# EdgeConv layer: normalised features, linear map, maximum over each node's edges

A Trainium2 kernel in raw Bass, and a series of changes to it. Each change is traced through the code, then its result is given.

The Vector engine takes row statistics, the Scalar engine normalises, and TensorE transposes and multiplies, so that `near_table` in HBM holds one mapped row per node. The Vector engine then sorts each node's edges: one edge per node and source tile is served by one-hot matmuls in 49 × 4 dense rounds, and the remaining ones ("losers") are gathered by Pool into `rows`, six slots of four steps. `chain_step` folds those rows into the two halves of `maxima`, which SP stores block by block into `running[0]` to `running[2]`; `finals` gathers each node's last row into `rowsF`, which is joined with the dense result and with `base`. `schedule()` fixes at build time where the chain steps stand among the other Vector pieces, and hand-written semaphores order the engines. If `flags` give a nonzero `disorder`, Pool runs `edge_by_edge`, which walks every edge instead.

## The inputs

The reference program's inputs, by name, type and shape:

~~~text
x: float32 [6250, 128]
src: int32 [206250]
dst: int32 [206250]
L0_gnn_W: float32 [128, 256]
L0_gnn_b: float32 [128]
~~~

## The kernel

This version passes the check below. Parts that the changes do not touch are left out, as marked.

~~~python
from contextlib import ExitStack
import concourse.bass as bass
from concourse import mybir
P = 128
F32 = mybir.dt.float32
BF16 = mybir.dt.bfloat16
I32 = mybir.dt.int32
I16 = mybir.dt.int16
U32 = mybir.dt.uint32
ALU = mybir.AluOpType
ACT = mybir.ActivationFunctionType
AX = mybir.AxisListType
EPS = 1e-5
LOW = -(2.0 ** 126)
GROUP = 4
STEPS = 8
GATHERS = 4
SLOTS = 6
FLYING = 2
KS = 64
KM = 48
SPAN = 1792
PARTS = ((0, 12, 160), (12, 49, 408))
OHS = 4
CHUNK = 481
CUT, CUT_CAP, CUT_LOW = 36, 304, 128
FINALS_AT = ((440, 0), (456, 1), (472, 2), (500, 3), (512, 4), (524, 5), (536, 6), (548, 7), (560, 8))
UNITS = ((0, 4), (4, 7), (7, 10), (10, 13))
PAD = 8190
IS_LOSER = 8192
J_AT = 14
SHIFT_AT = 20
def stages(h):
    a, z, _ = PARTS[h]
    return ((z - a) * KS - 1).bit_length()
def signed(v):
    return v - (1 << 32) if v >= 1 << 31 else v
FLAG_PIECES, WORD_PIECES, TREE_PIECES = 6, 5, 6
EARLY_TREES = 4
def schedule():
    pieces = [("lists", 7.4)] + [("check", 2.0)] * 3
    for i in range(21):
        pieces += [("sort", 1.6)]
    pieces += [("tiles", 2.4)] + [("flags", 1.9)] * FLAG_PIECES + [("words", 3.9)] * WORD_PIECES
    trees = 0
    for i in range(stages(1)):
        pieces += [("move", 3.8), ("move", 2.7)]
        if i >= stages(1) - EARLY_TREES:
            pieces += [("tree", 0.6)] * TREE_PIECES
            trees += 1
    pieces += [("list", 4.0), ("verdict", 3.0)]
    while trees < EARLY_TREES + 2:
        pieces += [("tree", 0.6)] * TREE_PIECES
        trees += 1
    for t in range(49):
        pieces += [("round", 1.85)] * 4
        if trees < 25:
            pieces += [("tree", 0.6)] * TREE_PIECES
            trees += 1
    first, total = PARTS[0][2], PARTS[0][2] + PARTS[1][2]
    now, issue, n, landed, steps = 0.0, 0.0, 0, [], []
    done, listed = [], None
    for k, (name, cost) in enumerate(pieces):
        now += cost
        here = []
        if name == "list":
            listed = now
        while n < total and len(here) < 4:
            if n % GATHERS == 0 and len(landed) <= n:
                b = n // GATHERS
                if n == first:
                    if listed is None:
                        break
                    issue = max(issue, listed)
                issue = max(issue, done[(b - SLOTS) * GATHERS + GATHERS - 1] + 0.2 if b >= SLOTS else 0.0)
                issue += GATHERS * (1.3 if name == "round" else 1.62)
                landed += [issue + 3.0] * GATHERS
            if landed[n] > now:
                break
            now += 0.4 if here else 0.22
            done.append(now)
            here.append(n)
            n += 1
        steps.append(here)
    return [name for name, _ in pieces], steps, list(range(n, total)), first, total
def edgeconv(nc, x, src, dst, W, b, out):
    nodes, D = x.shape
    edges = src.shape[0]
    tiles = -(-nodes // P)
    wide = tiles + 1
    full = nodes // P
    rest = nodes - full * P
    lastp = nodes // tiles
    lastj = nodes - lastp * tiles
    hop = -(-edges // (4 * P))
    WIN = SPAN + hop + 1
    chk_p = 125
    chk_w = edges // chk_p
    CT = sum(c for _, _, c in PARTS)
    spans = [(a, min(a + GROUP, tiles)) for a in range(0, tiles, GROUP)]
    groups = len(spans)
    chunks = [(a, min(a + 8, full)) for a in range(0, full, 8)]
    halves = [(0, 24), (24, tiles)]
    batches = [(a, min(a + 2, tiles)) for a in range(0, tiles, 2)]
    rounds = len(UNITS)
    names, served, rest_steps, first_steps, all_steps = schedule()
    first_blocks, all_blocks = first_steps // STEPS, all_steps // STEPS
    assert D == P and tiles == 49 and rest and 0 < lastj <= CUT and lastp == P - 1
    assert chk_p * chk_w == edges and (4 * P - 1) * hop < edges and UNITS[-1][1] * CHUNK >= nodes
    near_table = nc.dram_tensor("near_table", (tiles * P, D), F32, kind="Internal").ap()
    kept = (PARTS[0][2], CUT_CAP, STEPS + PARTS[1][2] - CUT_LOW)
    running = [nc.dram_tensor(f"running_max{h}", (P * c, D), F32, kind="Internal").ap() for h, c in enumerate(kept)]
    src_pad = nc.dram_tensor("src_pad", (edges + KS,), I32, kind="Internal").ap()
    winners = nc.dram_tensor("winners", (tiles, tiles * P), BF16, kind="Internal").ap()
    turned = nc.dram_tensor("turned", (tiles * P,), F32, kind="Internal").ap()
    running_by_part = [r.rearrange("(p t) d -> p t d", p=P) for r in running]
    near_tiles = near_table.rearrange("(j p) d -> p j d", p=P)
    x_tiles = x[0:full * P, :].rearrange("(j p) d -> p j d", p=P)
    x_rows = x[0:lastp * tiles, :].rearrange("(p j) d -> p j d", j=tiles)
    out_rows = out[0:lastp * tiles, :].rearrange("(p j) d -> p j d", j=tiles)
    most = lastp // 16 * 16
    with ExitStack() as ctx:
        def sb(name, shape, dt):
            return ctx.enter_context(nc.sbuf_tensor(name, shape, dt))
        def sem(name):
            return ctx.enter_context(nc.semaphore(name))
        near = sb("near", [P, tiles, 3, D], BF16)
        acc = sb("acc", [P, tiles * P], F32)
        base = sb("base", [P, tiles, D], F32)
        ohs = sb("ohs", [P, (OHS - 1) * tiles * P // 2], F32)
        hT = sb("hT", [P, tiles * P], F32)
        rows = sb("rows", [P, SLOTS * GATHERS, D], F32)
        maxima = sb("maxima", [P, 2, STEPS, D], F32)
        sorts_mem = sb("sorts_mem", [P, 2, KS, wide], I16)
        S0, S1 = sorts_mem[:, 0, :, :], sorts_mem[:, 1, :, :]
        k2 = sb("k2", [P, KM, wide], I16)
        M = sb("M", [P, tiles, wide], BF16)
# ... lines 138 to 196 left out
        L = ohs[:, 2304:2304 + tiles * KS].bitcast(I32).rearrange("p (j k) -> p j k", k=KS)
# ... lines 198 to 209 left out
        ps = ctx.enter_context(nc.psum_tensor("ps", [P, 8 * 512], F32))
        def bank(i):
            return ps[:, i * 512:(i + 1) * 512]
        def run_at(n):
            return maxima[:, n // STEPS % 2, n % STEPS, :]
# ... lines 215 to 287 left out
        def by_dve(t):
            return t % 4 == 3
        def act_count(t):
            return sum(not by_dve(i) for i in range(t))
        def homes(i):
            if i < first_blocks:
                return [(0, i * STEPS)]
            n = (i - first_blocks) * STEPS
            return [(1, n)] * (n < CUT_CAP) + [(2, 0)] * (n == 0) + [(2, n - CUT_LOW + STEPS)] * (n >= CUT_LOW)
        def stores_until(i):
            return sum(len(homes(c)) for c in range(i % 2, i + 1, 2))
        def is_step(n):
            return n not in (first_steps - 1, all_steps - 1)
        def gathers_of(b):
            return sum(is_step(n) for c in range(b % SLOTS, b + 1, SLOTS) for n in range(c * GATHERS, (c + 1) * GATHERS))
        @block.sync
        def _(sp):
# ... lines 305 to 311 left out
            sp.wait_ge(x_pad_set, 1)
            sp.dma_start(x_nat[0:rest, full, :], x[full * P:nodes, :]).then_inc(x_in[len(chunks)], 16)
            sp.wait_ge(win_in, 16)
            sp.wait_ge(chk_pad_set, 1)
            sp.dma_start(chk_i[0:chk_p, 0:chk_w], dst.rearrange("(p t) -> p t", t=chk_w)).then_inc(chk_in, 16)
            with nc.allow_non_contiguous_dma(reason="the first edge of the next row"):
                sp.dma_start(chk_i[0:chk_p - 1, chk_w:chk_w + 1],
                             bass.AP(dst.tensor, dst.offset + chk_w, [[chk_w, chk_p - 1], [1, 1]])).then_inc(chk_in, 16)
            sp.wait_ge(base_pad_set, 1)
            sp.dma_start(base[0:most, :, :], x_rows[0:most, :, :]).then_inc(xs_in, 16)
            sp.dma_start(base[most:lastp, :, :], x_rows[most:lastp, :, :]).then_inc(xs_in, 16)
            sp.dma_start(base[lastp:P, 0:lastj, :], x[lastp * tiles:nodes, :][None, :, :]).then_inc(xs_in, 16)
            for g, (a, z) in enumerate(spans):
                sp.wait_ge(near_ready, g + 1)
                sp.dma_start(near_tiles[:, a:z, :], x_nat[:, a:z, :]).then_inc(near_out, 16)
            stored = [0]
            def winners_store(b):
                a, z = batches[b]
                sp.wait_ge(m_ready, b + 1)
                if b >= 4 and stored[0] < b - 3:
                    sp.wait_ge(m_out[b % 4], 16 * (b // 4))
                    stored[0] = b - 3
                with nc.allow_non_contiguous_dma(reason="49 columns of every partition"):
                    sp.dma_start(winners[a:z, :].rearrange("t (p j) -> p t j", j=tiles),
                                 M[:, a:z, 0:tiles]).then_inc(m_out[b % 4], 16)
            def load(t):
                b = t // 2
                if t >= OHS:
                    sp.wait_ge(oh_used, t - OHS + 1)
                if stored[0] <= b:
                    for c in range(stored[0], b + 1):
                        sp.wait_ge(m_out[c % 4], 16 * (c // 4 + 1))
                    stored[0] = b + 1
                sp.dma_start(oh[t % OHS], winners[t:t + 1, :].to_broadcast([P, tiles * P])).then_inc(oh_in[t % OHS], 16)
            def maxima_store(i):
                sp.wait_ge(chain, (i + 1) * STEPS - (i == all_blocks - 1))
                for h, n in homes(i):
                    sp.dma_start(running_by_part[h][:, n:n + STEPS, :],
                                 maxima[:, i % 2, :, :]).then_inc(maxima_out[i % 2], 16)
            tree_pieces, rounds_done = 0, 0
            for k, name in enumerate(names):
# ... lines 353 to 373 left out
            for g, (a, z) in enumerate(spans):
                sp.wait_ge(final_ready, g + 1)
                sp.dma_start(out_rows[0:most, a:z, :], rowsF[0:most, a:z, :]).then_inc(out_done, 16)
                sp.dma_start(out_rows[most:lastp, a:z, :], rowsF[most:lastp, a:z, :]).then_inc(out_done, 16)
                if a < lastj:
                    z = min(z, lastj)
                    sp.dma_start(out[lastp * tiles + a:lastp * tiles + z, :][None, :, :],
                                 rowsF[lastp:P, a:z, :]).then_inc(out_done, 16)
            sp.wait_ge(out_done, 16 * (2 * groups + sum(a < lastj for a, _ in spans)))
        @block.scalar
        def _(act):
            act.dma_start(w_sb[:, :], W).then_inc(w_in, 16)
            act.dma_start(bias[:, :].rearrange("p (c d) -> p c d", d=D),
                          bass.AP(b.tensor, b.offset, [[0, 1], [0, GROUP], [1, D]])).then_inc(bias_in, 16)
            act.dma_start(src_pad[0:edges].rearrange("(p t) -> p t", t=chk_w),
                          src.rearrange("(p t) -> p t", t=chk_w)).then_inc(pad_in, 16)
# ... lines 390 to 393 left out
            def deviations(h):
                at = slice(*halves[h])
                act.wait_ge(var_ready, h + 1)
                nc.scalar.activation(std[:, at], var[:, at], ACT.Sqrt, bias=eps[:, 0:1]).then_inc(std_ready, 1)
            def normalise(g):
                act.wait_ge(rstd_ready, 1 if spans[g][1] <= halves[0][1] else 2)
                if g >= 2:
                    act.wait_ge(xT_made, g - 1)
                for j in range(*spans[g]):
                    last = nc.scalar.activation(xn[:, g % 2, j - spans[g][0], :], x_nat[:, j, :], ACT.Identity,
                                                bias=shift[:, j:j + 1], scale=rstd[:, j:j + 1])
                last.then_inc(xn_ready, 1)
            def relu(g):
                a, z = spans[g]
                act.wait_ge(xT_made, g + 1)
                nc.scalar.activation(hT[:, a * P:z * P], bank(g % 2)[:, 0:(z - a) * P], ACT.Relu).then_inc(hT_ready, 1)
            def near_copy(g):
                a, z = spans[g]
                act.wait_ge(near_made, g + 1)
                nc.scalar.copy(x_nat[:, a:z, :].rearrange("p j d -> p (j d)"),
                               bank(2 + g % 2)[:, 0:(z - a) * D]).then_inc(near_ready, 1)
# ... lines 415 to 424 left out
            def part(g, k, made, ready):
                a, z = spans[g]
                act.wait_ge(made, g + 1)
                nc.scalar.activation(near[:, a:z, k, :], bank(4 + g % 3)[:, 0:(z - a) * D].rearrange("p (j d) -> p j d", d=D),
                                     ACT.Identity, bias=row_low[:, 0:1] if k == 0 else 0.0,
                                     scale=is_row[:, 0:1]).then_inc(ready, 1)
# ... lines 431 to 440 left out
            def distances(g):
                if g == 0:
                    act.wait_ge(k2_ready, 1)
                if g >= 2:
                    act.wait_ge(y_free, g - 1)
                a, z = batches[g]
                for t in range(a, z):
                    nc.scalar.activation(y[g % 2][:, t - a, :, :], k2[:, :, :], ACT.Abs,
                                         bias=off[:, t:t + 1]).then_inc(y_made, 1)
            def one_hot(t):
                if by_dve(t):
                    return
                act.wait_ge(oh_in[t % OHS], 16 * (t // OHS + 1))
                nc.scalar.activation(oh[t % OHS], oh[t % OHS], ACT.Abs, bias=neg_l[:, 0:1]).then_inc(oh_abs, 1)
                act.wait_ge(oh_abs, act_count(t) + 1)
                nc.scalar.activation(oh[t % OHS], oh[t % OHS], ACT.Relu, bias=1.0, scale=-1.0).then_inc(oh_ready, 1)
# ... lines 457 to 462 left out
        def edge_by_edge(pool):
            HALF = P // 2
            LOAD = 1024
            near_T = near[:, :, :, :].rearrange("p j a d -> p (j a d)").bitcast(F32)[:, 0:tiles * P]
            x_again = near_T.rearrange("p (j d) -> p j d", d=D)
            best_T = acc
            edge_src = ohs[0:1, 0:LOAD].bitcast(I32)
            edge_dst = ohs[0:1, LOAD:2 * LOAD].bitcast(I32)
            some = ohs[:, 2 * LOAD:2 * LOAD + tiles]
            of_src, of_dst, larger = (spare[:, i:i + 1] for i in range(3))
            nc.gpsimd.memset(best_T[:, :], LOW)
            nc.gpsimd.memset(rowsF[:, :, :], LOW)
            nc.gpsimd.memset(end_row[:, :], 0)
            with pool.Fori(0, 2 * tiles) as i:
                with nc.allow_non_contiguous_dma(reason="a transpose that only unsorted edges need"):
                    nc.gpsimd.dma_start(near_T[:, bass.ds(i * HALF, HALF)],
                                        near_table[bass.ds(i * HALF, HALF), :].rearrange("n d -> d n")).then_inc(turned_in, 16)
                pool.wait_ge(turned_in, i * 16 + 16)
                pool.sem_inc(loop_turn, 1)
            def chunk(at, n, so_far):
                nc.gpsimd.dma_start(edge_src[:, 0:n], src[bass.ds(at, n)][None, :]).then_inc(edges_in, 16)
                nc.gpsimd.dma_start(edge_dst[:, 0:n], dst[bass.ds(at, n)][None, :]).then_inc(edges_in, 16)
                pool.wait_ge(edges_in, so_far)
                pool.sem_inc(loop_turn, 1)
                with pool.Fori(0, n) as e:
                    s = pool.value_load(edge_src[:, bass.ds(e, 1)], min_val=0, max_val=nodes - 1)
                    d = pool.value_load(edge_dst[:, bass.ds(e, 1)], min_val=0, max_val=nodes - 1)
                    pool.drain()
                    nc.gpsimd.tensor_copy(of_src, near_T[:, bass.ds(s, 1)])
                    nc.gpsimd.tensor_copy(of_dst, best_T[:, bass.ds(d, 1)])
                    pool.drain()
                    nc.gpsimd.tensor_scalar(larger, of_dst, of_src, None, ALU.max)
                    pool.drain()
                    nc.gpsimd.tensor_copy(best_T[:, bass.ds(d, 1)], larger)
            with pool.Fori(0, edges // LOAD) as c:
                chunk(c * LOAD, LOAD, c * 32 + 32)
            if edges % LOAD:
                chunk(edges // LOAD * LOAD, edges % LOAD, (edges // LOAD + 1) * 32)
            pool.drain()
            nc.gpsimd.tensor_scalar(near_T, best_T[:, :], LOW / 2, None, ALU.is_gt)
            pool.drain()
            nc.gpsimd.dma_start(turned[None, :], near_T[0:1, :]).then_inc(turned_out, 16)
            pool.wait_ge(turned_out, 16)
            nc.gpsimd.tensor_tensor(best_T[:, :], best_T[:, :], near_T, ALU.mult)
            nc.gpsimd.dma_start(some, turned.rearrange("(p j) -> p j", j=tiles)).then_inc(turned_out, 16)
            pool.drain()
            pool.wait_ge(turned_out, 32)
            nc.gpsimd.memset(x_again[:, :, :], 0.0)
            pool.drain()
            nc.gpsimd.dma_start(x_again[0:most, :, :], x_rows[0:most, :, :]).then_inc(turned_out, 16)
            nc.gpsimd.dma_start(x_again[most:lastp, :, :], x_rows[most:lastp, :, :]).then_inc(turned_out, 16)
            nc.gpsimd.dma_start(x_again[lastp:P, 0:lastj, :], x[lastp * tiles:nodes, :][None, :, :]).then_inc(turned_out, 16)
            pool.wait_ge(turned_out, 80)
            by_node = some[:, :, None].to_broadcast([P, tiles, D])
            nc.gpsimd.tensor_tensor(base[:, :, :], base[:, :, :], x_again[:, :, :], ALU.subtract)
            pool.drain()
            nc.gpsimd.tensor_tensor(base[:, :, :], base[:, :, :], by_node, ALU.mult)
            pool.drain()
            nc.gpsimd.tensor_tensor(base[:, :, :], base[:, :, :], x_again[:, :, :], ALU.add)
            pool.drain()
        @block.gpsimd
        def _(pool):
# ... lines 525 to 531 left out
            pool.wait_ge(begin_ready, 1)
            nc.gpsimd.indirect_dma_start(win_i, None, dst[:, None],
                                         bass.IndirectOffsetOnAxis(begin_i[:, 0:1], 0)).then_inc(win_in, 16)
            pool.wait_ge(pad_in, 32)
            for h, (a, z, _) in enumerate(PARTS):
                pool.wait_ge(starts_ready, h + 1)
                for j in range(a, z):
                    nc.gpsimd.indirect_dma_start(L[:, j, :], None, src_pad[:, None],
                                                 bass.IndirectOffsetOnAxis(start_i[:, j:j + 1], 0)).then_inc(list_in[h], 16)
            def finals(g):
                a, z = spans[g]
                for j in range(a, z):
                    h = 0 if j < PARTS[0][1] else 1 if j < CUT else 2
                    nc.gpsimd.indirect_dma_start(
                        rowsF[:, j, :], None, running[h][:, :],
                        bass.IndirectOffsetOnAxis(end_row[:, j:j + 1], 0)).then_inc(final_in[g], 16)
            def stored(blocks):
                for i in (blocks - 1, blocks - 2):
                    pool.wait_ge(maxima_out[i % 2], 16 * stores_until(i))
            pool.wait_ge(near_out, 16 * groups)
            for b in range(all_steps // GATHERS):
                if b == 0:
                    pool.wait_ge(lists_ready[0], 1)
                if b == first_steps // GATHERS:
                    pool.wait_ge(lists_ready[1], 1)
                if b >= SLOTS:
                    pool.wait_ge(chain, (b - SLOTS + 1) * GATHERS)
                if b >= FLYING:
                    pool.wait_ge(gathered[(b - FLYING) % SLOTS], 16 * gathers_of(b - FLYING))
                for n in range(b * GATHERS, (b + 1) * GATHERS):
                    if is_step(n):
                        nc.gpsimd.indirect_dma_start(
                            rows[:, n % (SLOTS * GATHERS), :], None, near_table[:, :],
                            bass.IndirectOffsetOnAxis(idx[:, n:n + 1], 0)).then_inc(gathered[b % SLOTS], 16)
                for n, g in FINALS_AT:
                    if n == (b + 1) * GATHERS:
                        if g == 0:
                            pool.wait_ge(m_ready, len(batches))
                            stored(first_blocks)
                        if spans[g][0] == PARTS[0][1]:
                            stored(first_blocks + CUT_CAP // STEPS)
                        finals(g)
            pool.wait_ge(disorder_ready, 1)
            with pool.If(pool.value_load(disorder[0:1, 0:1], min_val=0, max_val=1 << 23) > 0):
                pool.wait_ge(max_done, rounds * tiles)
                for _, g in FINALS_AT:
                    pool.wait_ge(final_in[g], 16 * GROUP)
                edge_by_edge(pool)
            pool.sem_inc(decided, 1)
            stored(all_blocks)
            for g in range(len(FINALS_AT), groups):
                finals(g)
        @block.tensor
        def _(pe):
            pe.wait_ge(ident_set, 1)
            pe.wait_ge(below_ready, 4)
            for c in range(4):
                last = nc.tensor.matmul(count_ps, below[:, c, :], ones[:, 0:1], start=c == 0, stop=c == 3)
            last.then_inc(count_made, 1)
            pe.wait_ge(w_ready, 1)
            nc.tensor.transpose(wT_ps[:, 0:D], w_sb[:, D:2 * D], ident[:, :])
            nc.tensor.transpose(wT_ps[:, D:2 * D], w_diff[:, :], ident[:, :]).then_inc(wT_made, 1)
            def transposes(g):
                a, z = spans[g]
                pe.wait_ge(xn_ready, g + 1)
                if g >= 2:
                    pe.wait_ge(hT_ready, g - 1)
                for i in range(z - a):
                    last = nc.tensor.transpose(bank(g % 2)[:, i * D:(i + 1) * D], xn[:, g % 2, i, :], ident[:, :])
                last.then_inc(xT_made, 1)
            def near_products(g):
                a, z = spans[g]
                pe.wait_ge(hT_ready, g + 1)
                if g >= 2:
                    pe.wait_ge(near_ready, g - 1)
                for j in range(a, z):
                    last = nc.tensor.matmul(bank(2 + g % 2)[:, (j - a) * D:(j - a + 1) * D], hT[:, j * P:(j + 1) * P],
                                            wT[:, 0, :], start=True, stop=True)
                last.then_inc(near_made, 1)
# ... lines 611 to 616 left out
            def whole(g):
                a, z = spans[g]
                if g >= 3:
                    pe.wait_ge(low_ready, g - 2)
                for j in range(a, z):
                    last = nc.tensor.matmul(bank(4 + g % 3)[:, (j - a) * D:(j - a + 1) * D], hT[:, j * P:(j + 1) * P],
                                            wT[:, 0, :], start=j == a, stop=j == z - 1)
                last.then_inc(whole_made, 1)
            def less(g, k, ready, made):
                a, z = spans[g]
                pe.wait_ge(ready, g + 1)
                nc.tensor.matmul(bank(4 + g % 3)[:, 0:(z - a) * D], minus[:, :], near[:, a:z, k, :],
                                 start=False, stop=True, skip_group_check=True).then_inc(made, 1)
# ... lines 630 to 652 left out
            pe.wait_ge(flags_ready, 1)
            nc.tensor.matmul(flag_ps, ones[:, :], flags[:, :], start=True, stop=True).then_inc(flags_made, 1)
            pe.wait_ge(disorder_ready, 1)
            for t in range(tiles):
# ... lines 657 to 682 left out
        def _(dve):
            own = [0]
            def then(ins):
                own[0] += 1
                ins.then_inc(dve_step, 1)
            def settled():
                dve.wait_ge(dve_step, own[0])
            V = nc.vector
            V.memset(base[96:P, lastj:tiles, :], 0.0).then_inc(base_pad_set, 1)
            V.memset(chk_i[:, chk_w:chk_w + 1], 1 << 14).then_inc(chk_pad_set, 1)
            then(V.memset(ones[:, :], 1.0))
# ... lines 694 to 697 left out
            V.memset(zero_i[:, :], 0).then_inc(zero_set, 1)
            dve.wait_ge(iota_set, 5)
            then(V.tensor_copy(hop_f[:, :], hop_i[:, :]))
            then(V.tensor_copy(part_f[:, :], part_i[:, :]))
# ... lines 702 to 704 left out
            settled()
            V.tensor_scalar(ident[:, :], iota_f[:, :], part_f[:, 0:1], None, ALU.is_equal).then_inc(ident_set, 1)
            V.tensor_scalar(minus[:, :], iota_f[:, :], part_f[:, 0:1], -1.0, ALU.is_equal, ALU.mult).then_inc(ident_set, 1)
            dve.wait_ge(smp_in, 16)
            then(V.tensor_copy(smp[:, :], smp_i[:, :]))
            settled()
            for c in range(4):
                V.tensor_scalar(below[:, c, :], hop_f[:, :], smp[:, c:c + 1], None, ALU.is_gt).then_inc(below_ready, 1)
            then(V.tensor_scalar(past[:, :], tgt[:, :], float(nodes), float(edges), ALU.is_ge, ALU.mult))
            then(V.tensor_scalar(neg_l[:, :], part_f[:, :], -1.0, None, ALU.mult))
# ... lines 715 to 717 left out
            then(V.tensor_scalar(tgt[:, :], tgt[:, :], float(nodes - 1), None, ALU.min))
            dve.wait_ge(count_made, 1)
            then(V.tensor_scalar(begin_f[:, :], count_ps, float(hop), float(-hop), ALU.mult, ALU.add))
            settled()
            then(V.tensor_scalar(begin_f[:, :], begin_f[:, :], 0.0, float(edges - WIN), ALU.max, ALU.min))
            settled()
            V.tensor_copy(begin_i[:, :], begin_f[:, :]).then_inc(begin_ready, 1)
            dve.wait_ge(w_in, 16)
            V.tensor_tensor(w_diff[:, :], w_sb[:, 0:D], w_sb[:, D:2 * D], ALU.subtract).then_inc(w_ready, 1)
            def statistics(h):
                for j in range(*halves[h]):
                    if j % 8 == 0:
                        dve.wait_ge(x_in[j // 8], 16)
                    then(V.bn_stats(stats[:, j, :], x_nat[:, j, :]))
                settled()
# ... lines 733 to 738 left out
                settled()
                V.scalar_tensor_tensor(var[:, at], var[:, at], 1.0 / D, std[:, at], ALU.mult, ALU.add).then_inc(var_ready, 1)
            def scales(h):
                at = slice(*halves[h])
                dve.wait_ge(std_ready, h + 1)
                then(V.reciprocal(rstd[:, at], std[:, at]))
                settled()
                V.scalar_tensor_tensor(shift[:, at], twice_mean[:, at], -0.5, rstd[:, at],
                                       ALU.mult, ALU.mult).then_inc(rstd_ready, 1)
            def find(a, z):
                for c in range(a, z, 8):
                    then(V.max_index(pos[:, c:c + 8], tgt[:, c:c + 8], win))
# ... lines 751 to 763 left out
            scales(0)
            dve.wait_ge(iota_set, 6)
            then(V.tensor_copy(iot16[:, :], iot_s))
            dve.wait_ge(win_in, 16)
            then(V.tensor_copy(win, win_i))
            settled()
# ... lines 770 to 783 left out
            def check():
                dve.wait_ge(chk_in, 32)
                then(V.tensor_copy(chk[0:chk_p, :], chk_i[0:chk_p, :]))
                yield
# ... lines 788 to 796 left out
            def columns(h):
                a, z, _ = PARTS[h]
                return a, z, (wide if z == tiles else z)
            def lists(h):
                a, z, q = columns(h)
                dve.wait_ge(list_in[h], 16 * (z - a))
                then(V.tensor_tensor(S1[:, :, a:q], iota_f[:, 0:KS, None].to_broadcast([P, KS, q - a]),
                                     deg[:, None, a:q].to_broadcast([P, KS, q - a]), ALU.is_ge))
                settled()
                then(V.scalar_tensor_tensor(S0[:, :, a:z], S1[:, :, a:z], float(PAD),
                                            L[:, a:z, :].rearrange("p j k -> p k j"), ALU.mult, ALU.max))
                settled()
            def merges():
                m = 2
                while m <= KS:
                    yield m, 0
                    d = m // 4
                    while d:
                        yield m, d
                        d //= 2
                    m *= 2
# ... lines 818 to 836 left out
            def tile_numbers():
                settled()
                tiles_of = S0[:, 0:KM, :]
                then(V.tensor_scalar(tiles_of, S1[:, 0:KM, :], 0x3f80, None, ALU.bitwise_and))
                settled()
                V.tensor_tensor(k2[:, :, :], S1[:, 0:KM, :], tiles_of, ALU.add).then_inc(k2_ready, 1)
                dve.wait_ge(k2_ready, 1)
            def loser_flags(h):
                a, z, q = columns(h)
                n = q - a
                S = S1[:, :, a:q]
                J = S0[:, :, a:q]
# ... lines 849 to 868 left out
                lin = picks[h][:, 0:real * KS].rearrange("p (j k) -> p k j", k=KS)
                then(V.tensor_tensor(lin, eq[:, :, 0:real], ne[:, :, 0:real], ALU.mult))
                yield
                settled()
                yield
            def loser_words(h):
                a, z, _ = columns(h)
                n = z - a
                at = n * KS
                pick, r = picks[h][:, 0:at], prefix[h][:, 0:at]
                cap = PARTS[h][2]
                settled()
                then(V.tensor_tensor_scan(r, pick, pick, 0.0, ALU.add, ALU.max))
                yield
                by_j = words[h][0][:, 0:at].rearrange("p (j k) -> p j k", k=KS)
                then(V.scalar_tensor_tensor(by_j, pick.rearrange("p (j k) -> p j k", k=KS), float(IS_LOSER),
                                            S1[:, :, a:z].rearrange("p k j -> p j k"), ALU.mult, ALU.add))
                yield
                settled()
                then(V.scalar_tensor_tensor(words[h][1][:, 0:at], r, -1.0, iot16[:, 0:at], ALU.mult, ALU.add))
                then(V.scalar_tensor_tensor(by_j, iota_f[:, 0:n, None].to_broadcast([P, n, KS]), float(1 << J_AT), by_j,
                                            ALU.mult, ALU.add))
                then(V.tensor_copy(tot[:, 1:n + 1], r[:, KS - 1:at:KS]))
                then(V.memset(tot[:, 0:1], 0.0))
                yield
                settled()
                then(V.tensor_scalar(words[h][1][:, 0:at], words[h][1][:, 0:at], SHIFT_AT, None, ALU.logical_shift_left))
                then(V.tensor_tensor(has[:, 0:n], tot[:, 1:n + 1], tot[:, 0:n], ALU.is_gt))
                then(V.tensor_scalar(end_f[:, a:z], tot[:, 1:n + 1], float(cap - 1), None, ALU.min))
                then(V.tensor_scalar(flags[:, 4 + h:5 + h], tot[:, n:n + 1], float(cap - 1), None, ALU.is_gt))
                if h:
                    before = tot[:, CUT - a:CUT - a + 1]
                    then(V.tensor_scalar(flags[:, 6:7], before, float(CUT_CAP - 1), None, ALU.is_gt))
                    then(V.tensor_scalar(flags[0:lastp, 7:8], before[0:lastp, :], float(CUT_LOW), None, ALU.is_lt))
                yield
                settled()
                then(V.tensor_tensor(words[h][0][:, 0:at], words[h][0][:, 0:at], words[h][1][:, 0:at], ALU.bitwise_or))
                if h:
                    early, late = end_f[:, a:CUT], end_f[:, CUT:z]
                    then(V.tensor_scalar(early, early, float(CUT_CAP - 1), None, ALU.min))
                    then(V.tensor_scalar(late, late, float(STEPS - CUT_LOW), 0.0, ALU.add, ALU.max))
                    settled()
                then(V.tensor_tensor(cnt[:, 0:n], end_f[:, a:z], has[:, 0:n], ALU.mult))
                settled()
                for at, end, rows_kept in ((a, CUT, kept[1]), (CUT, z, kept[2])) if h else ((a, z, kept[0]),):
                    then(V.scalar_tensor_tensor(end_row[:, at:end], part_f[:, 0:1].to_broadcast([P, end - at]),
                                                float(rows_kept), cnt[:, at - a:end - a], ALU.mult, ALU.add))
                yield
            def compact(h):
                a, z, _ = columns(h)
                T = (z - a) * KS
                cap = PARTS[h][2]
                for i in range(stages(h)):
                    one, two, off_word = words[h][i % 2], words[h][1 - i % 2], words[h][2]
                    d, bit = 1 << i, 1 << (SHIFT_AT + i)
                    mask = IS_LOSER | (2 * bit - (1 << SHIFT_AT))
                    need = cap if i == stages(h) - 1 else T
                    top = min(need, T - d)
                    settled()
                    then(V.tensor_scalar(off_word[:, d:top + d], one[:, d:top + d], signed(mask), signed(IS_LOSER | bit),
                                         ALU.bitwise_and, ALU.bitwise_xor))
                    then(V.tensor_scalar(two[:, 0:top], one[:, d:top + d], signed(~bit & (1 << 32) - 1), None, ALU.bitwise_and))
                    if top < need:
                        then(V.tensor_copy(two[:, top:need], one[:, top:need]))
                    yield
                    settled()
                    then(V.copy_predicated(two[:, 0:top], off_word[:, d:top + d], one[:, 0:top]))
                    yield
            def loser_list(h):
                cap = PARTS[h][2]
                at = sum(c for _, _, c in PARTS[:h])
                done = words[h][stages(h) % 2][:, 0:cap]
                of_j, low = words[h][2][:, 0:cap], words[h][1 - stages(h) % 2][:, 0:cap]
                settled()
                then(V.tensor_scalar(low, done, IS_LOSER - 1, None, ALU.bitwise_and))
                then(V.tensor_scalar(of_j, done, J_AT, 63, ALU.logical_shift_right, ALU.bitwise_and))
                settled()
                then(V.tensor_tensor(fresh[:, at + 1:at + cap], of_j[:, 1:cap], of_j[:, 0:cap - 1], ALU.not_equal))
                then(V.memset(fresh[:, at:at + 1], 1.0))
                V.tensor_scalar(idx[:, at:at + cap], low, float(nodes - 1), None, ALU.min).then_inc(lists_ready[h], 1)
                settled()
                then(V.tensor_scalar(fresh[:, at:at + cap], fresh[:, at:at + cap], LOW, None, ALU.mult))
                dve.wait_ge(lists_ready[h], 1)
                settled()
            def chain_step(n):
                b, i = n // GATHERS, n // STEPS
                if n % GATHERS == 0:
                    dve.wait_ge(gathered[b % SLOTS], 16 * gathers_of(b))
                if n and is_step(n):
                    dve.wait_ge(chain, n)
                if i and n % STEPS == STEPS - 1 and n < all_steps - 1:
                    dve.wait_ge(maxima_out[(i - 1) % 2], 16 * stores_until(i - 1))
                if is_step(n):
                    V.scalar_tensor_tensor(run_at(n + 1), run_at(n), fresh[:, n:n + 1],
                                           rows[:, n % (SLOTS * GATHERS), :], ALU.add, ALU.max).then_inc(chain, 1)
                elif n < all_steps - 1:
                    V.memset(run_at(n + 1), LOW).then_inc(chain, 1)
            def tree(g):
                a, z = batches[g]
                n = z - a
                dve.wait_ge(y_made, z)
                if g:
                    dve.wait_ge(m_ready, g)
                V.tensor_tensor(least[:, 0:n, 0:24, :], y[g % 2][:, 0:n, 0:24, :], y[g % 2][:, 0:n, 24:48, :],
                                ALU.min).then_inc(y_free, 1)
                yield
                dve.wait_ge(y_free, g + 1)
                for d in (12, 6, 3):
                    then(V.tensor_tensor(least[:, 0:n, 0:d, :], least[:, 0:n, 0:d, :], least[:, 0:n, d:2 * d, :], ALU.min))
                    yield
                    settled()
                then(V.tensor_tensor(least[:, 0:n, 0, :], least[:, 0:n, 0, :], least[:, 0:n, 1, :], ALU.min))
                yield
                settled()
                V.scalar_tensor_tensor(M[:, a:z, :], least[:, 0:n, 0, :], float(P - 1), least[:, 0:n, 2, :],
                                       ALU.min, ALU.min).then_inc(m_ready, 1)
                yield
            def verdict():
                dve.wait_ge(base_ready, groups)
                settled()
                V.memset(spare[:, 1:2], 0.0).then_inc(flags_ready, 1)
                dve.wait_ge(flags_made, 1)
                then(V.tensor_copy(flag_s[:, :], flag_ps))
                settled()
                then(V.tensor_scalar(flag_s[:, 3:4], flag_s[:, 3:4], float(nodes), None, ALU.not_equal))
                settled()
                then(V.tensor_reduce(spare[:, 0:1], flag_s[:, :], AX.X, ALU.add))
                settled()
                V.tensor_copy(disorder[:, :], spare[:, 0:1]).then_inc(disorder_ready, 1)
            def one_hot(t):
                dve.wait_ge(oh_in[t % OHS], 16 * (t // OHS + 1))
                V.tensor_scalar(oh[t % OHS], oh[t % OHS], part_f[:, 0:1], None, ALU.is_equal).then_inc(oh_equal, 1)
            def dense_round(n):
                r = n % rounds
                a, z = UNITS[r]
                into = acc[:, a * CHUNK:z * CHUNK].rearrange("p (c w) -> p c w", w=CHUNK)
                found = ps[:, 4 * (n % 2) * 512:4 * (n % 2 + 1) * 512].rearrange("p (c w) -> p c w", w=512)[:, 0:z - a, 0:CHUNK]
                dve.wait_ge(dense_made, n + 1)
                if n < rounds:
                    V.tensor_copy(into, found).then_inc(max_done, 1)
                else:
                    dve.wait_ge(max_done, n - rounds + 1)
                    V.tensor_tensor(into, found, into, ALU.max).then_inc(max_done, 1)
            lists(0)
            for i in range(len(steps_of_sort)):
# ... lines 1014 to 1023 left out
            for k, name in enumerate(names):
# ... lines 1025 to 1035 left out
                if name == "words":
                    if wordings == 0:
                        dve.wait_ge(near_out, 16 * groups)
                    next(wording)
                    wordings += 1
# ... lines 1041 to 1061 left out
            for g, (a, z) in enumerate(spans):
                dve.wait_ge(accT_made, g + 1)
                dve.wait_ge(final_in[g], 16 * (z - a))
                found = bank(g % 4)[:, 0:(z - a) * D].rearrange("p (j d) -> p j d", d=D)
                V.tensor_tensor(rowsF[:, a:z, :], found, rowsF[:, a:z, :], ALU.max).then_inc(joined, 1)
                dve.wait_ge(joined, g + 1)
                V.tensor_tensor(rowsF[:, a:z, :], rowsF[:, a:z, :], base[:, a:z, :], ALU.add).then_inc(final_ready, 1)
def kernel(**inputs):
    import numpy as np
# ... lines 1071 to 1074 left out
    for name in ["x", "src", "dst", "L0_gnn_W", "L0_gnn_b"]:
        a = np.ascontiguousarray(inputs[name])
        arrays[f"in_{name}"] = a
        args.append(nc.dram_tensor(f"in_{name}", a.shape, mybir.dt.from_np(a.dtype), kind="ExternalInput").ap())
    args.append(nc.dram_tensor("out_x", inputs["x"].shape, F32, kind="ExternalOutput").ap())
# ... lines 1080 to 1082 left out
~~~

## The check

Each version is built for the chip and then run in the instruction-level simulator with its race detector on. The run must end, and the outputs must be finite and agree with the reference within bounds. A version can fail by a data race (a PSUM bank conflict among them), a semaphore race, a deadlock, NaN or inf, wrong values, a read of memory that it has not written, or a refusal by the build. The simulator fills memory that was never written with NaN and refuses most reads of bytes that still belong to an earlier tile.

## Change 1, to the kernel above

~~~diff
--- before.py
+++ after.py
@@ -73,7 +73,7 @@
                         break
                     issue = max(issue, listed)
                 issue = max(issue, done[(b - SLOTS) * GATHERS + GATHERS - 1] + 0.2 if b >= SLOTS else 0.0)
-                issue += GATHERS * (1.3 if name == "round" else 1.62)
+                issue += GATHERS * (1.28 if name == "round" else 1.42)
                 landed += [issue + 3.0] * GATHERS
             if landed[n] > now:
                 break
@@ -105,7 +105,7 @@
     rounds = len(UNITS)
     names, served, rest_steps, first_steps, all_steps = schedule()
     first_blocks, all_blocks = first_steps // STEPS, all_steps // STEPS
-    assert D == P and tiles == 49 and rest and 0 < lastj <= CUT and lastp == P - 1
+    assert D == P and tiles == 49 and rest and 0 < lastj < tiles and lastp == P - 1
     assert chk_p * chk_w == edges and (4 * P - 1) * hop < edges and UNITS[-1][1] * CHUNK >= nodes
     near_table = nc.dram_tensor("near_table", (tiles * P, D), F32, kind="Internal").ap()
     kept = (PARTS[0][2], CUT_CAP, STEPS + PARTS[1][2] - CUT_LOW)
~~~

The change lowers the per-gather issue costs in `schedule()` and relaxes the assertion on `lastj` from `<= CUT` to `< tiles`. Two things are to be checked: whether each `chain_step` in the new order still follows the Vector work, such as `m_ready` and `lists_ready`, that its gathers wait for, and whether `lastj` still suits `flags[0:lastp, 7:8]`, which leaves out the last partition.

Pool issues gathers from step 160 on after `lists_ready[1]`, and from step 440 on after `m_ready` reaches 25. `schedule()` breaks at `n == first` until `listed` is set, so step 160 follows the `list` piece. Step 440 opens the 71st batch from there; a batch costs at least 4 × 1.28 = 5.12, so it lands 71 × 5.12 + 3.0 = 366.5 or more after `listed`. The 25th tree closes 3.0 + 7.2 + 19 × 11.0 = 219.2 after `listed`, plus at most 1.42 per four steps served. Before `list` the pieces take 172.7 and 25 batches land by 145, so at most 340 steps remain below 440: 121. Since 340 is below 366, step 440 follows every tree.

The next assertion keeps `nodes` within 13 × 481 = 6253, and 127 × 49 = 6223, so `lastj` is at most 30. Column 7 guards `running[2]`, read for columns from 36 up. On partition 127 the output store ends at `min(z, lastj)`, so those columns never reach `out`.

Verdict: it passes the check.

Result: the version passed the check.

## Change 2, to the kernel above

~~~diff
--- before.py
+++ after.py
@@ -73,7 +73,7 @@
                         break
                     issue = max(issue, listed)
                 issue = max(issue, done[(b - SLOTS) * GATHERS + GATHERS - 1] + 0.2 if b >= SLOTS else 0.0)
-                issue += GATHERS * (1.3 if name == "round" else 1.62)
+                issue += GATHERS * (1.28 if name == "round" else 1.42)
                 landed += [issue + 3.0] * GATHERS
             if landed[n] > now:
                 break
@@ -899,7 +899,7 @@
                 if h:
                     before = tot[:, CUT - a:CUT - a + 1]
                     then(V.tensor_scalar(flags[:, 6:7], before, float(CUT_CAP - 1), None, ALU.is_gt))
-                    then(V.tensor_scalar(flags[0:lastp, 7:8], before[0:lastp, :], float(CUT_LOW), None, ALU.is_lt))
+                    then(V.tensor_scalar(flags[:, 7:8], before, float(CUT_LOW), None, ALU.is_lt))
                 yield
                 settled()
                 then(V.tensor_tensor(words[h][0][:, 0:at], words[h][0][:, 0:at], words[h][1][:, 0:at], ALU.bitwise_or))
~~~

The change lowers the per-gather issue costs in `schedule()` and extends the `CUT_LOW` comparison into `flags` column 7 to all partitions. Two things are to be checked: whether the output stays right for whatever partition `lastp` puts into `flags` and hence `disorder`, and whether every `chain_step` in the new order still follows the Vector work that its gathers wait for.

`before` is `tot[:, 24:25]`, written on all 128 partitions by `tensor_copy`, so row 127 of column 7 gets 0 or 1. The `flag_ps` matmul sums the rows, `verdict` adds the columns, and a sum above 0 sends Pool into `edge_by_edge`. That path sets `best_T` and `rowsF` to `LOW` and `end_row` to 0, then folds every edge into `best_T`. A 1 selects it; a 0 leaves the choice to the other flags. With `end_row` 0, groups 9 to 12 then gather the `LOW` in row 0 of `running[2]`, so both paths give the maximum over the same edges.

Gathers from step 160 on need `lists_ready[1]`; `schedule()` breaks at `n == first` until `listed` is set. Gathers from 440 on need `m_ready` at 25. Step 440 opens the 71st batch after `listed`, so it lands at least 71 × 5.12 + 3.0 = 366.5 later. The last tree closes after 219.2 plus at most 1.42 per four steps. As 25 batches land by 145, inside the 172.7 before `list`, at most 340 steps, or 121, are added: 340 in all. The order holds.

Verdict: it passes the check.

Result: the version passed the check.

## Change 3, to the kernel above

~~~diff
--- before.py
+++ after.py
@@ -105,7 +105,7 @@
     rounds = len(UNITS)
     names, served, rest_steps, first_steps, all_steps = schedule()
     first_blocks, all_blocks = first_steps // STEPS, all_steps // STEPS
-    assert D == P and tiles == 49 and rest and 0 < lastj <= CUT and lastp == P - 1
+    assert D == P and tiles == 49 and rest and 0 < lastj < tiles and lastp == P - 1
     assert chk_p * chk_w == edges and (4 * P - 1) * hop < edges and UNITS[-1][1] * CHUNK >= nodes
     near_table = nc.dram_tensor("near_table", (tiles * P, D), F32, kind="Internal").ap()
     kept = (PARTS[0][2], CUT_CAP, STEPS + PARTS[1][2] - CUT_LOW)
@@ -899,7 +899,7 @@
                 if h:
                     before = tot[:, CUT - a:CUT - a + 1]
                     then(V.tensor_scalar(flags[:, 6:7], before, float(CUT_CAP - 1), None, ALU.is_gt))
-                    then(V.tensor_scalar(flags[0:lastp, 7:8], before[0:lastp, :], float(CUT_LOW), None, ALU.is_lt))
+                    then(V.tensor_scalar(flags[:, 7:8], before, float(CUT_LOW), None, ALU.is_lt))
                 yield
                 settled()
                 then(V.tensor_tensor(words[h][0][:, 0:at], words[h][0][:, 0:at], words[h][1][:, 0:at], ALU.bitwise_or))
~~~

The change relaxes the assertion on `lastj` from `<= CUT` to `< tiles` and extends the `CUT_LOW` comparison into `flags` column 7 to all partitions. Two things are to be checked: whether the output stays right for whatever `before` on partition `lastp` adds to `disorder`, and whether the rest of the kernel holds for every `lastj` that the new assertion admits.

`before` is `tot[:, 24:25]`, the running count of losers after column 35, and `tensor_copy` writes it on all 128 partitions. Row 127 of column 7 therefore becomes 0 or 1, and the `flag_ps` matmul and `verdict` add it to `disorder`. With a 1, Pool enters `edge_by_edge` after `max_done` reaches 196 and the nine issued `final_in` groups reach 64, all of which are raised without Pool's decision. The path sets `best_T` and `rowsF` to `LOW` and folds every edge into `best_T`. It zeroes `end_row`, so groups 9 to 12 then gather row 0 of `running[2]`, the `LOW` that `chain_step(159)` wrote and `homes(20)` stored. With a 0, the other flags decide. Either route gives the same maximum.

`UNITS[-1][1] * CHUNK >= nodes` stays in force: 13 × 481 = 6253. With `lastp` 127 and 49 tiles, `lastj` is `nodes` − 6223, at most 30. The bound `< tiles` thus admits no `lastj` above `CUT` = 36, and the memset and stores sliced by `lastj` keep their range.

Verdict: it passes the check.

Result: the version passed the check.

## Change 4, to the kernel above

~~~diff
--- before.py
+++ after.py
@@ -563,18 +563,22 @@
                         nc.gpsimd.indirect_dma_start(
                             rows[:, n % (SLOTS * GATHERS), :], None, near_table[:, :],
                             bass.IndirectOffsetOnAxis(idx[:, n:n + 1], 0)).then_inc(gathered[b % SLOTS], 16)
-                for n, g in FINALS_AT:
-                    if n == (b + 1) * GATHERS:
-                        if g == 0:
-                            pool.wait_ge(m_ready, len(batches))
-                            stored(first_blocks)
-                        if spans[g][0] == PARTS[0][1]:
-                            stored(first_blocks + CUT_CAP // STEPS)
-                        finals(g)
+            def finals(g):
+                a, z = spans[g]
+                for j in range(a, z):
+                    nc.gpsimd.indirect_dma_start(
+                        rowsF[:, j, :], None, running[0 if j < PARTS[0][1] else 1][:, :],
+                        bass.IndirectOffsetOnAxis(end_row[:, j:j + 1], 0)).then_inc(final_in[g], 16)
+            pool.wait_ge(m_ready, len(batches))
+            for h in range(2):
+                pool.wait_ge(maxima_out[h], 16 * ((first_blocks + 1 - h) // 2))
+            first_groups = PARTS[0][1] // GROUP
+            for g in range(first_groups):
+                finals(g)
             pool.wait_ge(disorder_ready, 1)
             with pool.If(pool.value_load(disorder[0:1, 0:1], min_val=0, max_val=1 << 23) > 0):
                 pool.wait_ge(max_done, rounds * tiles)
-                for _, g in FINALS_AT:
+                for g in range(first_groups):
                     pool.wait_ge(final_in[g], 16 * GROUP)
                 edge_by_edge(pool)
             pool.sem_inc(decided, 1)
~~~

The change takes the `FINALS_AT` gathers out of the gather loop, redefines `finals` to choose between `running[0]` and `running[1]`, and issues the first `PARTS[0][1] // GROUP` groups after the loop. Two things are to be checked: whether every group whose `final_in` the Vector engine awaits is still issued, and whether `finals` reads, for each column, the buffer that `end_row` and `homes` assume.

`spans` holds 13 groups, twelve of `GROUP` = 4 columns and one of a single column. `first_groups` is 12 // 4 = 3, so the new loop issues groups 0 to 2. The closing loop `for g in range(len(FINALS_AT), groups)` starts at 9 and issues groups 9 to 12. Groups 3 to 8 have no gather left.

In its last loop the Vector engine finishes groups 0 to 2, taking `joined` and `final_ready` to 3, and then waits for `final_in[3]` at 16 × 4 = 64. Only `finals(3)` raises that semaphore, and Pool's program ends after `finals(12)`. Hence `joined` and `final_ready` never reach 4, SP stays at `sp.wait_ge(final_ready, g + 1)` with g = 3, and the run deadlocks.

The buffer choice is a second fault: columns 36 to 48 now read `running[1]`, while `end_row` counts 288 rows per partition for `running[2]`. Its largest index, 127 × 288 + 287 = 36863, lies within the 38912 rows, so it yields wrong values but stops nothing; the missing signal is met first.

Verdict: it deadlocks.

Result: the version deadlocked.

~~~text
DeadlockException: Deadlock detected!
simulate(): machine quiescent with 42 timeline(s) still parked — deadlock:
  core 0 I-443: parked on SemWait { wait: SyncWait { sync_type: semaphore, id: 195, ant_name: Some("final_ready"), wait_mode: sem_ge_imm, wait_value: Some(4), wait_reg: None }, receive_overhead_ns: 0 }
  core 0 I-5999: parked on DeviceAcquire { device: Engine { engine: PE, component: WAIT_STAGE }, role: OTHER, parts: DeviceParts { mask: 65535, mode: 0 } }
  core 0 I-5999: parked on SemWait { wait: SyncWait { sync_type: semaphore, id: 194, ant_name: Some("joined"), wait_mode: sem_ge_imm, wait_value: Some(4), wait_reg: None }, receive_overhead_ns: 29 }
  core 0 I-6000: parked on DeviceAcquire { device: Engine { engine: PE, component: WAIT_STAGE }, role: OTHER, parts: DeviceParts { mask: 65535, mode: 0 } }
[cut]
~~~
